# A change to a kernel

A Trainium2 kernel in raw Bass. Each change is traced through the code before it is run; then its result is given, and at the end why.

## The inputs

From the reference program:

~~~python
kernel_name = 'mk_xattn_ffn_d1_seqx_r8_f188b9'
~~~

The reference program's inputs, by name, type and shape:

~~~text
x: float32 [8, 128, 256]
ctx_2048: float32 [8, 128, 256]
L0_xattn_time_decay: float32 [256]
L0_xattn_time_first: float32 [256]
L0_ffn_norm_w: float32 [256]
L0_ffn_gate_w: float32 [32, 256]
L0_ffn_w13: float32 [32, 256, 256]
L0_ffn_w2: float32 [32, 128, 256]
L0_ffn_shared_gate_w: float32 [256, 128]
L0_ffn_shared_up_w: float32 [256, 128]
L0_ffn_shared_down_w: float32 [128, 256]
~~~

## The kernel

This version passes the check below. Parts that the changes do not touch are left out, as marked.

~~~python
import concourse.bass as bass
from concourse import mybir
from contextlib import ExitStack
F32 = mybir.dt.float32
BF16 = mybir.dt.bfloat16
I32 = mybir.dt.int32
U32 = mybir.dt.uint32
ALU = mybir.AluOpType
ACT = mybir.ActivationFunctionType
AX = mybir.AxisListType
P = 128
B, T, C = 8, 128, 256
E, K, F = 32, 4, 128
CAP = 2 * B * T * K // E
HC = C // P
ROWS_E = B * T
LN_EPS, RMS_EPS = 1e-5, 1e-6
EXP_LN = 6
PICKS = B * T * K
RW = C + 2 * K
OUTSIDE = 16384
U_MAX = 60.0
POOL_SUMS = (1, 3, 6)
FIRST = 2
W2L = 4
W13L = 8
EARLY = 8
XB = 6
AHEAD = 2
SHARED_AFTER = 5
YB = 8
def xattn_moe(nc, x, ctx_in, time_decay, time_first, norm_w, gate_w, w13, w2, sh_gate, sh_up, sh_down, out):
    ctx = ExitStack()
    with ctx:
        def sb(name, shape, dt=F32):
            return ctx.enter_context(nc.sbuf_tensor(name, shape, dt))
        def sem(name):
            return ctx.enter_context(nc.semaphore(name))
        rows_in = nc.dram_tensor("rows_in", (E * ROWS_E, RW), F32, kind="Internal").ap()
        rows_out = nc.dram_tensor("rows_out", (PICKS, C), F32, kind="Internal").ap()
        last_rows = nc.dram_tensor("last_rows", (E, C), F32, kind="Internal").ap()
        x_all = sb("x_all", [P, B, C])
        v_all = sb("v_all", [P, B, C])
        base_all = sb("base_all", [P, B, C])
# ... lines 45 to 49 left out
        fits = sb("fits", [P, B, K])
        last_all = sb("last_all", [P, B * K], I32)
        late_all = sb("late_all", [P, B * K], I32)
        big = sb("big", [P, E], I32)
        slot_max = sb("slot_max", [P, 1])
        slot_top = sb("slot_top", [P, 1])
        overflow = sb("overflow", [P, 1], I32)
# ... lines 57 to 63 left out
        td, tf, nw = (cols6[:, HC * m:HC * (m + 1)] for m in range(3))
# ... lines 65 to 84 left out
        S = sb("S", [P, 2, 2, HC, T])
        ND = sb("ND", [P, 2, 2, HC, T])
        ln_den = sb("ln_den", [P, 2, HC, T])
        R0 = sb("R0", [P, 2, HC, T])
        DR = sb("DR", [P, 2, HC, T])
        R = sb("R", [P, 2, HC, T])
        Y = sb("Y", [P, 2, HC, T])
# ... lines 92 to 111 left out
        slots = sb("slots", [P, 2, E])
        picked = sb("picked", [P, 2, K, E])
        last_idx = sb("last_idx", [P, 2], I32)
        late_row = sb("late_row", [P, C])
        w13_all = sb("w13_all", [P, E, HC, 2, F])
        w13_flat = w13_all[:, :, :, :, :].rearrange("p e h a f -> p (e h a f)")
        w2_all = sb("w2_all", [P, E, C])
        xg = [sb(f"xg{q}", [P, 2, RW]) for q in range(XB)]
        own = sb("own", [P, E, 2, K])
        owned = sb("owned", [P, E, 2])
        pick_idx = sb("pick_idx", [P, E, 2], I32)
        xT = sb("xT", [P, 2, HC, CAP])
        zeros = xT[:, :, :, :].rearrange("p j h s -> p (j h s)")[:, 0:2 * RW]
        sg = sb("sg", [P, 2, CAP])
        act_t = sb("act_t", [P, 2, CAP])
        sg_all = sb("sg_all", [P, B, T])
        yo = [home[:, 2 * q:2 * q + 2, :] for home in (v_all, x_all) for q in range(YB // 2)]
        G = w13_flat[:, 0:B * K * C].rearrange("p (b k c) -> p b k c", b=B, k=K)
        at = B * K * C
        res = w13_flat[:, at:at + B * C].rearrange("p (b c) -> p b c", b=B)
# ... lines 132 to 135 left out
        bank = [ctx.enter_context(nc.psum_tensor(f"bank{i}", [P, 512], F32)) for i in range(8)]
        XT = [bank[j][:, :].rearrange("p (a h t) -> p a h t", a=2, h=HC) for j in range(2)]
        YT = [bank[2 + j][:, 0:C] for j in range(2)]
        NT = [bank[4 + j][:, 0:C].rearrange("p (h t) -> p h t", h=HC) for j in range(2)]
        LG = bank[6][:, 0:E]
        PO = bank[6][:, 64:64 + E]
        TOT = bank[6][:, 128:128 + E]
        SGU = bank[7][:, 0:2 * T].rearrange("p (a t) -> p a t", a=2)
        GWT = bank[7][:, 320:320 + HC * E].rearrange("p (h e) -> p h e", h=HC)
        COLT = bank[7][:, 256:256 + 3 * HC]
        FX = [bank[j][:, :].rearrange("p (h s) -> p h s", h=HC) for j in range(2)]
        FG = [bank[2 + j][:, :].rearrange("p (a s) -> p a s", a=2) for j in range(2)]
        FY = [bank[4 + j][:, :].rearrange("p (a c) -> p a c", a=2) for j in range(2)]
        names = """held_pool colT_ready cols6_done x0_in x1_in v0_in v1_in col_in gw_in sh_in sdn_in zero_set consts ident_set tri_set
            st1_done mv1_done low_done ve1_done rstd1_done nb1_done decay_e tf_clamped cols_done decay_done gwT_ready gwT_done
            ek_ready ekv_ready xt_ready col0_done scan_done nd_done ln_ready r0_ready dr_done recip_done y_ready yt_ready x1_ready st2_done
            mv2_done ve2_done rs2_done nm2_done one_rs2_done nb2_done n_ready base_ready nt_ready hT_ready lg_ready
            top_ready idx_done expert_ready nmax_done ew_ready rsum_done w_done tagged onehot_done mask_ready
            pos_ready slots_done picked_done slot_ready own_done owned_done pick_ready fits_done last_all_done last_set slot_max_done slot_top_done overflow_done fixed pickno_ready
            gu_ready gu_done sh_s sh_a tot_ready big_done beyond_done sh_y sh_b f_xt f_x f_g f_s f_a f_y f_yo tail_part res_ready weighted pool_part_done pool_res_ready""".split()
        s = {n: sem(n) for n in names}
        scattered = [sem(f"scattered{b}") for b in range(B)]
        w13_in = [sem(f"w13_in{g}") for g in range(W13L)]
        w2_in = [sem(f"w2_in{g}") for g in range(W2L)]
        xg_in = [sem(f"xg_in{q}") for q in range(XB)]
        row_out = [sem(f"row_out{q}") for q in range(YB)]
        gathered = [sem(f"gathered{b}") for b in range(B + 1)]
        last_stored = [sem(f"last_stored{q}") for q in range(YB)]
        zeroed = [sem(f"zeroed{a}") for a in range(2)]
        last_in = sem("last_in")
        late_out = sem("late_out")
        out_done = sem("out_done")
        pool_out_done = sem("pool_out_done")
        def run(stages):
            for n in range(min(lag for lag, _ in stages), B + max(lag for lag, _ in stages)):
                for lag, stage in stages:
                    if 0 <= n - lag < B:
                        stage(n - lag, (n - lag) % 2)
        block = ctx.enter_context(nc.Block())
        @block.sync
        def _(sp):
            xv = x.rearrange("b t c -> t b c")
            vv = ctx_in.rearrange("b t c -> t b c")
            for lo, hi, x_in, v_in in ((0, FIRST, "x0_in", "v0_in"), (FIRST, B, "x1_in", "v1_in")):
                sp.dma_start(x_all[:, lo:hi, :], xv[:, lo:hi, :]).then_inc(s[x_in], 16)
                if lo == 0:
                    sp.dma_start(gw[:, :], gate_w).then_inc(s["gw_in"], 16)
                sp.dma_start(v_all[:, lo:hi, :], vv[:, lo:hi, :]).then_inc(s[v_in], 16)
            sp.dma_start(sgu[:, :, 0, :], sh_gate.rearrange("(h p) f -> p h f", p=P)).then_inc(s["sh_in"], 16)
# ... lines 185 to 187 left out
            def load_w13(g):
                sp.dma_start(w13_all[:, g * n:(g + 1) * n].rearrange("p e h a f -> p (e h) (a f)"),
                             w13[g * n:(g + 1) * n].rearrange("e (h p) f -> p (e h) f", p=P)).then_inc(w13_in[g], 16)
            def load_w2(g):
                sp.dma_start(w2_all[:, g * m:(g + 1) * m, :], w2[g * m:(g + 1) * m].rearrange("e p c -> p e c"))\
                    .then_inc(w2_in[g], 16)
            sp.wait_ge(s["zero_set"], 1)
            zv = rows_in.rearrange("(e n) c -> n e c", n=ROWS_E)
            for a in range(2):
                for e in range(0, E, 2):
                    sp.dma_start(zv[a * P:(a + 1) * P, e:e + 2, :],
                                 zeros.rearrange("p (e c) -> p e c", e=2)).then_inc(zeroed[a], 16)
            sp.dma_start(sdn[:, :], sh_down).then_inc(s["sdn_in"], 16)
            for g in range(EARLY):
                load_w13(g)
                if g % 2 == 0:
                    load_w2(g // 2)
            def load_rows(e):
                sp.dma_start(xg[e % XB][:, :, :],
                             rows_in[e * ROWS_E:e * ROWS_E + CAP, :].rearrange("(a p) c -> p a c", p=P))\
                    .then_inc(xg_in[e % XB], 16)
            def store_last(e):
                sp.wait_ge(s["f_yo"], e + 1)
                sp.dma_start(last_rows[e:e + 1, :], yo[e % YB][P - 1:P, 1, :]).then_inc(last_stored[e % YB], 16)
            for b in range(B):
                sp.wait_ge(scattered[b], 16 * K)
            for e in range(XB):
                load_rows(e)
            for e in range(E):
                if e + XB < E:
                    sp.wait_ge(s["f_xt"], e + 1)
                    sp.wait_ge(s["own_done"], e + 1)
                    load_rows(e + XB)
                if e % 2 == 0 and EARLY + e // 2 < W13L:
                    load_w13(EARLY + e // 2)
                    if (EARLY + e // 2) % 2 == 0:
                        load_w2((EARLY + e // 2) // 2)
                if e:
                    store_last(e - 1)
            store_last(E - 1)
            ov = out.rearrange("b t c -> t b c")
            for q in range(YB):
                sp.wait_ge(row_out[q], 32 * E // YB)
            sp.wait_ge(s["fixed"], 1)
            picks = rows_out.rearrange("(b p k) c -> b p k c", b=B, k=K)
            for b in range(B):
                for n, ks in enumerate((slice(0, K),) if b < B - 1 else (slice(0, K // 2), slice(K // 2, K))):
                    sp.dma_start(G[:, b, ks], picks[b, :, ks, :]).then_inc(gathered[b + n], 16)
            mine = [b for b in range(B) if b not in POOL_SUMS]
            for n, b in enumerate(mine):
                sp.wait_ge(s["res_ready"], n + 1)
                sp.dma_start(ov[:, b:b + 1, :], res[:, b:b + 1, :]).then_inc(out_done, 16)
            sp.wait_ge(out_done, 16 * len(mine))
            for q in range(YB):
                sp.wait_ge(last_stored[q], 16 * E // YB)
        @block.gpsimd
        def _(pool):
            pool.memset(zeros, 0.0).then_inc(s["zero_set"], 1)
            pool.memset(ident[:, :], 0.0).then_inc(s["ident_set"], 1)
            pool.memset(tri[:, :], 1.0).then_inc(s["tri_set"], 1)
            pool.memset(ones[:, :], 1.0).then_inc(s["consts"], 1)
            pool.memset(late_row[:, :], 0.0).then_inc(s["consts"], 1)
            pool.memset(neg_half[:, :], -0.5).then_inc(s["consts"], 1)
            for m, (mul, add) in enumerate(((1.0, LN_EPS), (1.0 + RMS_EPS, LN_EPS * RMS_EPS))):
                pool.memset(var_mul[:, m:m + 1], mul).then_inc(s["consts"], 1)
                pool.memset(var_add[:, m:m + 1], add).then_inc(s["consts"], 1)
            pool.iota(iota_e[:, :], [[1, E]], base=1, channel_multiplier=0,
                      allow_small_or_imprecise_dtypes=True).then_inc(s["consts"], 1)
            pool.iota(slot0[:, :], [[ROWS_E, E]], base=0, channel_multiplier=0,
                      allow_small_or_imprecise_dtypes=True).then_inc(s["consts"], 1)
            pool.iota(tags[:, :, K:2 * K], [[T * K, B], [1, K]], base=-OUTSIDE, channel_multiplier=K,
                      allow_small_or_imprecise_dtypes=True).then_inc(s["pickno_ready"], 1)
            pool.wait_ge(s["ident_set"], 1)
            pool.affine_select(out=ident[:, :], in_=ident[:, :], compare_op=ALU.not_equal, fill=1.0, base=0,
                               pattern=[[-1, P]], channel_multiplier=1).then_inc(s["ident_set"], 1)
            pool.wait_ge(s["tri_set"], 1)
            pool.affine_select(out=tri[:, :], in_=tri[:, :], compare_op=ALU.is_gt, fill=0.0, base=0,
                               pattern=[[1, P]], channel_multiplier=-1).then_inc(s["tri_set"], 1)
            pool.wait_ge(s["consts"], 9)
            for n, (lo, hi) in enumerate(((0, FIRST), (FIRST, B))):
                pool.wait_ge(s["mv1_done"], hi)
                pool.tensor_scalar(ve1[:, lo:hi], mv1[:, lo:hi, 1], LN_EPS, 1.0, ALU.add, ALU.mult).then_inc(s["ve1_done"], 1)
                pool.wait_ge(s["ve1_done"], n + 1)
                pool.tensor_tensor(rstd1[:, lo:hi], ve1[:, lo:hi], neg_half[:, lo:hi], ALU.pow).then_inc(s["rstd1_done"], 1)
            def norm_scales(b, j):
                pool.wait_ge(s["ve2_done"], b + 1)
                pool.tensor_tensor(rs2[:, j, :], ve2[:, j, :], neg_half[:, 0:2], ALU.pow).then_inc(s["rs2_done"], 1)
# ... lines 275 to 286 left out
            pool.wait_ge(s["slot_max_done"], 1)
            pool.partition_all_reduce(slot_top[:, :], slot_max[:, :], P, bass.bass_isa.ReduceOp.max).then_inc(s["slot_top_done"], 1)
            def scatter_out(e, q):
                pool.wait_ge(s["pick_ready"], e + 1)
                pool.wait_ge(s["f_yo"], e + 1)
                pool.sem_inc(s["held_pool"], 1)
                for a in range(2):
                    pool.indirect_dma_start(rows_out, bass.IndirectOffsetOnAxis(ap=pick_idx[:, e, a:a + 1], axis=0),
                                            yo[q][:, a, :], None, bounds_check=PICKS - 1, oob_is_err=False)\
                        .then_inc(row_out[q], 16)
            pool.wait_ge(s["overflow_done"], 1)
            pool.wait_ge(s["last_all_done"], 2)
            flag = pool.value_load(overflow[0:1, 0:1], min_val=0, max_val=1)
            for e in range(E):
                scatter_out(e, e % YB)
            with pool.If(flag != 0):
                for q in range(YB):
                    pool.wait_ge(last_stored[q], 16 * E // YB)
                for m in range(B * K):
                    pool.tensor_copy(last_idx[:, 0:1], last_all[:, m:m + 1]).then_inc(s["last_set"], 1)
                    pool.tensor_copy(last_idx[:, 1:2], late_all[:, m:m + 1]).then_inc(s["last_set"], 1)
                    pool.wait_ge(s["last_set"], 2 * m + 2)
                    pool.indirect_dma_start(late_row[:, :], None, last_rows,
                                            bass.IndirectOffsetOnAxis(ap=last_idx[:, 0:1], axis=0),
                                            bounds_check=E - 1, oob_is_err=False).then_inc(last_in, 16)
                    pool.wait_ge(last_in, 16 * (m + 1))
                    pool.indirect_dma_start(rows_out, bass.IndirectOffsetOnAxis(ap=last_idx[:, 1:2], axis=0),
                                            late_row[:, :], None, bounds_check=PICKS - 1, oob_is_err=False)\
# ... lines 315 to 317 left out
            for n, b in enumerate(POOL_SUMS):
                for k in range(K):
                    src = base_all[:, b, :] if k == 0 else pool_part[:, k - 1, :]
                    dst = res[:, b, :] if k == K - 1 else pool_part[:, k, :]
                    pool.wait_ge(s["weighted"], K * n + k + 1)
                    if k:
                        pool.wait_ge(s["pool_part_done"], (K - 1) * n + k)
                    pool.tensor_tensor(dst, G[:, b, k, :], src, ALU.add)\
                        .then_inc(s["pool_res_ready" if k == K - 1 else "pool_part_done"], 1)
        @block.scalar
        def _(act):
# ... lines 329 to 346 left out
            def exp_k(b, j):
                act.wait_ge(s["nb1_done"], 1 if b < FIRST else 2)
                if b >= 2:
                    act.wait_ge(s["xt_ready"], b - 1)
                act.activation(ek[:, j, :], x_all[:, bass.ds(b, 1), :].rearrange("p o c -> p (o c)"), ACT.Exp,
                               bias=nb1[:, bass.ds(b, 1)], scale=rstd1[:, bass.ds(b, 1)]).then_inc(s["ek_ready"], 1)
# ... lines 353 to 374 left out
            def normed(b, j):
                act.wait_ge(s["nb2_done"], b + 1)
                act.activation(n_row[:, b, 0:C], x1[:, j, :], ACT.Identity, bias=nb2[:, j, 1:2],
                               scale=rs2[:, j, 1:2]).then_inc(s["n_ready"], 1)
            def base(b, j):
                act.wait_ge(s["one_rs2_done"], b + 1)
                act.activation(base_all[:, bass.ds(b, 1), :].rearrange("p o c -> p (o c)"), x1[:, j, :], ACT.Identity,
                               bias=nb2[:, j, 0:1], scale=one_rs2[:, j, :]).then_inc(s["base_ready"], 1)
            def normed_T(b, j):
                act.wait_ge(s["nt_ready"], b + 1)
                if b >= 2:
                    act.wait_ge(s["gu_ready"], b - 1)
                for h in range(HC):
                    act.activation(hT[:, j, h, :], NT[j][:, h, :], ACT.Copy, scale=nw[:, h:h + 1]).then_inc(s["hT_ready"], 1)
            def negative_max(b, j):
                act.wait_ge(s["top_ready"], b + 1)
                if b >= 2:
                    act.wait_ge(s["ew_ready"], b - 1)
                act.activation(nmax[:, j, :], top8[:, j, 0:1], ACT.Copy, scale=-1.0).then_inc(s["nmax_done"], 1)
            def pick_weights(b, j):
                act.wait_ge(s["nmax_done"], b + 1)
                act.activation(ew[:, b, :], top8[:, j, 0:K], ACT.Exp, bias=nmax[:, j, :],
                               accum_out=esum[:, b:b + 1]).then_inc(s["ew_ready"], 1)
            def tag_rows(b, j):
                act.wait_ge(s["expert_ready"], b + 1)
                act.activation(n_row[:, b, C:RW], tags[:, b, :], ACT.Copy).then_inc(s["tagged"], 1)
            def shared_to_sbuf(b, j):
                act.wait_ge(s["gu_ready"], b + 1)
                act.activation(gu_all[:, :, b, :], SGU, ACT.Copy).then_inc(s["gu_done"], 1)
            run([(-2, exp_k), (3, negative_max), (2, shifts), (2, normed), (3, pick_weights), (0, first_reciprocal),
                 (2, normed_T), (3, shared_to_sbuf), (3, tag_rows), (2, base)])
            act.wait_ge(s["gu_done"], B)
            act.activation(sg_all[:, :, :], gu_all[:, 0], ACT.Silu).then_inc(s["sh_s"], 1)
            def rows_to_sbuf(e, j):
                act.wait_ge(s["f_xt"], e + 1)
                act.wait_ge(s["f_g"], e - 1) if e >= 2 else None
                for h in range(HC):
                    act.activation(xT[:, j, h, :], FX[j][:, h, :], ACT.Copy, scale=nw[:, h:h + 1]).then_inc(s["f_x"], 1)
            def silu(e, j):
                act.wait_ge(s["f_g"], e + 1)
                act.wait_ge(s["f_a"], e - 1) if e >= 2 else None
                act.activation(sg[:, j, :], FG[j][:, 0, :], ACT.Silu).then_inc(s["f_s"], 1)
            rows_to_sbuf(0, 0)
            for e in range(E):
                if e < E - 1:
                    rows_to_sbuf(e + 1, (e + 1) % 2)
                silu(e, e % 2)
            act.wait_ge(s["sh_b"], B // 2)
            act.wait_ge(s["w_done"], 1)
            for b in POOL_SUMS:
                act.wait_ge(gathered[b], 16)
                for k in range(K):
                    act.activation(G[:, b, k, :], G[:, b, k, :], ACT.Copy, scale=w_all[:, b, k:k + 1])\
                        .then_inc(s["weighted"], 1)
            ov = out.rearrange("b t c -> t b c")
            for n, b in enumerate(POOL_SUMS):
                act.wait_ge(s["pool_res_ready"], n + 1)
                act.dma_start(ov[:, b:b + 1, :], res[:, b:b + 1, :]).then_inc(pool_out_done, 16)
            act.wait_ge(pool_out_done, 16 * len(POOL_SUMS))
        @block.vector
        def _(dve):
            def first_shift(n, lo, hi):
                dve.wait_ge(s["mv1_done"], hi)
                dve.wait_ge(s["rstd1_done"], n + 1)
                dve.scalar_tensor_tensor(out=nb1[:, lo:hi], in0=mv1[:, lo:hi, 0], scalar=-1.0, in1=rstd1[:, lo:hi],
                                         op0=ALU.mult, op1=ALU.mult).then_inc(s["nb1_done"], 1)
            def first_stats(lo, hi):
                for b in range(lo, hi):
                    dve.bn_stats(st1[:, b, :], x_all[:, b, :]).then_inc(s["st1_done"], 1)
                dve.wait_ge(s["st1_done"], hi)
                for b in range(lo, hi):
                    dve.bn_aggr(mv1[:, b, :], st1[:, b, :]).then_inc(s["mv1_done"], 1)
            dve.wait_ge(s["x0_in"], 16)
            first_stats(0, FIRST)
            dve.wait_ge(s["cols6_done"], 1)
            dve.tensor_scalar(tfc[:, :], tf, U_MAX, -U_MAX, ALU.min, ALU.max).then_inc(s["tf_clamped"], 1)
            dve.wait_ge(s["tf_clamped"], 1)
            dve.tensor_scalar(low[:, :], tfc[:, :], 0.0, -1.0, ALU.max, ALU.mult).then_inc(s["low_done"], 1)
            first_shift(0, 0, FIRST)
            dve.wait_ge(s["cols_done"], 1)
# ... lines 455 to 457 left out
            dve.memset(decay[:, :, :, 0:1], 0.0).then_inc(s["decay_done"], 1)
            dve.wait_ge(s["decay_done"], HC + 1)
            dve.wait_ge(s["cols_done"], 4)
            dve.wait_ge(s["consts"], 9)
            def others_stats(b, j):
                if b == 0:
                    dve.wait_ge(s["x1_in"], 16)
                    first_stats(FIRST, B)
            def others_shift(b, j):
                if b == 0:
                    first_shift(1, FIRST, B)
            def times_v(b, j):
                if b in (0, FIRST):
                    dve.wait_ge(s["v1_in" if b else "v0_in"], 16)
                dve.wait_ge(s["ek_ready"], b + 1)
                dve.tensor_tensor(ekv[:, j, :], ek[:, j, :], v_all[:, b, :], ALU.mult).then_inc(s["ekv_ready"], 1)
            def scan(b, j):
                dve.wait_ge(s["xt_ready"], b + 1)
                if b >= 2:
                    dve.wait_ge(s["nd_done"], HC * (b - 1))
                dve.tensor_tensor_scan(S[:, j].rearrange("p a h t -> p (a h t)"),
                                       decay[:, :, :, :].rearrange("p a h t -> p (a h t)"),
                                       XT[j].rearrange("p a h t -> p (a h t)"), 0.0, ALU.mult, ALU.add)\
                    .then_inc(s["scan_done"], 1)
# ... lines 482 to 491 left out
            def newton_product(b, j):
                dve.wait_ge(s["r0_ready"], HC * (b + 1))
                dve.wait_ge(s["nd_done"], HC * (b + 1))
                if b >= 2:
                    dve.wait_ge(s["recip_done"], b - 1)
                dve.scalar_tensor_tensor(out=DR[:, j], in0=ND[:, j, 0], scalar=-1.0, in1=R0[:, j],
                                         op0=ALU.mult, op1=ALU.mult).then_inc(s["dr_done"], 1)
            def newton_step(b, j):
                dve.wait_ge(s["dr_done"], b + 1)
                if b >= 2:
                    dve.wait_ge(s["y_ready"], b - 1)
                dve.scalar_tensor_tensor(out=R[:, j], in0=DR[:, j], scalar=2.0, in1=R0[:, j],
                                         op0=ALU.add, op1=ALU.mult).then_inc(s["recip_done"], 1)
            def quotient(b, j):
                dve.wait_ge(s["recip_done"], b + 1)
                if b >= 2:
                    dve.wait_ge(s["yt_ready"], b - 1)
                dve.tensor_tensor(Y[:, j], ND[:, j, 1], R[:, j], ALU.mult).then_inc(s["y_ready"], 1)
            def residual(b, j):
                dve.wait_ge(s["yt_ready"], b + 1)
                if b >= 2:
                    dve.wait_ge(s["base_ready"], b - 1)
                dve.tensor_tensor(x1[:, j, :], YT[j], x_all[:, b, :], ALU.add).then_inc(s["x1_ready"], 1)
            def stats(b, j):
                dve.wait_ge(s["x1_ready"], b + 1)
                dve.bn_stats(st2[:, j, :], x1[:, j, :]).then_inc(s["st2_done"], 1)
            def mean_var(b, j):
                dve.wait_ge(s["st2_done"], b + 1)
                if b >= 2:
                    dve.wait_ge(s["nm2_done"], b - 1)
                    dve.wait_ge(s["ve2_done"], b - 1)
                dve.bn_aggr(mv2[:, j, :], st2[:, j, :]).then_inc(s["mv2_done"], 1)
            def variances(b, j):
                dve.wait_ge(s["mv2_done"], b + 1)
                if b >= 2:
                    dve.wait_ge(s["rs2_done"], b - 1)
                dve.scalar_tensor_tensor(out=ve2[:, j, :], in0=var_mul[:, :], scalar=mv2[:, j, 1:2], in1=var_add[:, :],
                                         op0=ALU.mult, op1=ALU.add).then_inc(s["ve2_done"], 1)
            def top_logits(b, j):
                dve.wait_ge(s["lg_ready"], b + 1)
                if b >= 2:
                    dve.wait_ge(s["nmax_done"], b - 1)
                    dve.wait_ge(s["ew_ready"], b - 1)
                dve.max(top8[:, j, :], LG).then_inc(s["top_ready"], 1)
            def top_experts(b, j):
                dve.wait_ge(s["top_ready"], b + 1)
                dve.max_index(idx8[:, j, :], top8[:, j, :], LG).then_inc(s["idx_done"], 1)
            def expert_tags(b, j):
                dve.wait_ge(s["idx_done"], b + 1)
                dve.tensor_scalar(tags[:, b, 0:K], idx8[:, j, 0:K], 1.0, None, ALU.add).then_inc(s["expert_ready"], 1)
            def one_hot(b, j):
                dve.wait_ge(s["expert_ready"], b + 1)
                dve.tensor_tensor(onehot[:, j, :, :], iota_e[:, :].unsqueeze(1).to_broadcast([P, K, E]),
                                  tags[:, b, 0:K].unsqueeze(2).to_broadcast([P, K, E]), ALU.is_equal)\
                    .then_inc(s["onehot_done"], 1)
            def picks_mask(b, j):
                dve.wait_ge(s["onehot_done"], b + 1)
                with nc.allow_low_precision("zeros and ones"):
                    dve.tensor_reduce(mask[:, b, :], onehot[:, j, :, :].rearrange("p k e -> p e k"), AX.X, ALU.add)\
                        .then_inc(s["mask_ready"], 1)
            def next_slots(b, j):
                dve.wait_ge(s["pos_ready"], b + 1)
                dve.tensor_tensor(slots[:, j, :], PO, slot0[:, :], ALU.add).then_inc(s["slots_done"], 1)
            def picked_slots(b, j):
                dve.wait_ge(s["slots_done"], b + 1)
                dve.tensor_tensor(picked[:, j], onehot[:, j, :, :], slots[:, j, :].unsqueeze(1).to_broadcast([P, K, E]),
                                  ALU.mult).then_inc(s["picked_done"], 1)
            def slot_numbers(b, j):
                dve.wait_ge(s["picked_done"], b + 1)
                with nc.allow_low_precision("row numbers are whole numbers below 2^15"):
                    dve.tensor_reduce(slot_all[:, b, :], picked[:, j], AX.X, ALU.add).then_inc(s["slot_ready"], 1)
            run([(0, scan), (3, top_logits), (0, num_den), (3, top_experts), (1, newton_product), (3, expert_tags),
                 (1, newton_step), (3, one_hot), (1, quotient), (3, picks_mask), (-1, times_v), (-1, others_stats), (0, others_shift), (1, residual),
                 (3, next_slots), (1, stats), (3, picked_slots), (1, mean_var), (3, slot_numbers), (1, variances)])
            dve.wait_ge(s["sh_s"], 1)
            dve.tensor_tensor(sg_all[:, :, :], sg_all[:, :, :], gu_all[:, 1], ALU.mult).then_inc(s["sh_a"], 1)
            dve.wait_ge(s["tot_ready"], 1)
            dve.tensor_scalar(big[:, :], TOT, CAP / 2 + 0.5, None, ALU.is_gt).then_inc(s["big_done"], 1)
            for c in range(B // 2):
                dve.wait_ge(s["sh_y"], c + 1)
                dve.wait_ge(s["base_ready"], 2 * c + 2)
                dve.tensor_tensor(base_all[:, 2 * c:2 * c + 2, :], base_all[:, 2 * c:2 * c + 2, :], FY[c % 2],
                                  ALU.add).then_inc(s["sh_b"], 1)
            dve.wait_ge(s["ew_ready"], B)
            dve.reciprocal(rsum[:, :], esum[:, :]).then_inc(s["rsum_done"], 1)
# ... lines 577 to 582 left out
            dve.scalar_tensor_tensor(out=beyond[:, :, :], in0=tags[:, :, 0:K], scalar=float(-ROWS_E),
                                     in1=slot_all[:, :, :], op0=ALU.mult, op1=ALU.add).then_inc(s["beyond_done"], 1)
            dve.wait_ge(s["beyond_done"], 1)
            dve.tensor_reduce(slot_max[:, :], beyond[:, :, :].rearrange("p b k -> p (b k)"), AX.X, ALU.max)\
                .then_inc(s["slot_max_done"], 1)
# ... lines 588 to 598 left out
            def picks_of_slots(e):
                rows = xg[e % XB]
                dve.wait_ge(xg_in[e % XB], 16 * (e // XB + 1))
                dve.scalar_tensor_tensor(out=own[:, e], in0=rows[:, :, C:C + K], scalar=iota_e[:, e:e + 1],
                                         in1=rows[:, :, C + K:RW], op0=ALU.is_equal, op1=ALU.mult)\
                    .then_inc(s["own_done"], 1)
                dve.wait_ge(s["own_done"], e + 1)
                dve.tensor_reduce(owned[:, e], own[:, e], AX.X, ALU.add).then_inc(s["owned_done"], 1)
                dve.wait_ge(s["owned_done"], e + 1)
                dve.tensor_scalar(pick_idx[:, e, :], owned[:, e], float(OUTSIDE), None, ALU.add)\
                    .then_inc(s["pick_ready"], 1)
            def gated(e, j):
                dve.wait_ge(s["f_s"], e + 1)
                dve.wait_ge(s["f_y"], e - 1) if e >= 2 else None
                dve.tensor_tensor(act_t[:, j, :], sg[:, j, :], FG[j][:, 1, :], ALU.mult).then_inc(s["f_a"], 1)
            def rows_out_to_sbuf(e, q, n):
                dve.wait_ge(s["f_y"], e + 1)
                if e >= YB:
                    dve.wait_ge(row_out[q], 32 * n)
                    dve.wait_ge(last_stored[q], 16 * n)
                dve.tensor_copy(yo[q], FY[q % 2]).then_inc(s["f_yo"], 1)
            for e in range(AHEAD):
                picks_of_slots(e)
# ... lines 622 to 627 left out
            rows_out_to_sbuf(E - 1, YB - 1, E // YB - 1)
            dve.wait_ge(s["sh_b"], B // 2)
            dve.wait_ge(s["w_done"], 1)
            mine = [b for b in range(B) if b not in POOL_SUMS]
            for n, b in enumerate(mine):
                dve.wait_ge(gathered[b], 16)
                for k in range(K):
                    src = base_all[:, b, :] if k == 0 else part[:, n % 2, k - 1, :]
                    dst = res[:, b, :] if k == K - 1 else part[:, n % 2, k, :]
                    if k:
                        dve.wait_ge(s["tail_part"], (K - 1) * n + k)
                    if b == B - 1 and k == K // 2:
                        dve.wait_ge(gathered[B], 16)
                    dve.scalar_tensor_tensor(out=dst, in0=G[:, b, k, :], scalar=w_all[:, b, k:k + 1], in1=src,
                                             op0=ALU.mult, op1=ALU.add)\
                        .then_inc(s["res_ready" if k == K - 1 else "tail_part"], 1)
        @block.tensor
        def _(pe):
            pe.wait_ge(s["ident_set"], 2)
            pe.wait_ge(s["col_in"], 48)
            nc.tensor.transpose(COLT, rows6[:, :], ident[0:3 * HC, 0:3 * HC]).then_inc(s["colT_ready"], 1)
            pe.wait_ge(s["gw_in"], 16)
            pe.wait_ge(s["cols6_done"], 1)
            for h in range(HC):
                last = nc.tensor.transpose(GWT[:, h, :], gw[:, h * P:(h + 1) * P], ident[0:E, 0:E])
            last.then_inc(s["gwT_ready"], 1)
            pe.wait_ge(s["gwT_done"], 1)
            pe.wait_ge(s["tri_set"], 2)
            pe.wait_ge(s["consts"], 9)
            def to_channels(b, j):
                pe.wait_ge(s["ekv_ready"], b + 1)
                if b >= 2:
                    pe.wait_ge(s["nd_done"], 2 * b - 2)
                    pe.wait_ge(s["col0_done"], b - 1)
                for a, src in enumerate((ek, ekv)):
                    for h in range(HC):
                        last = nc.tensor.transpose(XT[j][:, a, h, :], src[:, j, h * P:(h + 1) * P], ident[:, :])
                last.then_inc(s["xt_ready"], 1)
            def to_tokens(b, j):
                pe.wait_ge(s["y_ready"], b + 1)
                if b >= 2:
                    pe.wait_ge(s["x1_ready"], b - 1)
                for h in range(HC):
                    last = nc.tensor.transpose(YT[j][:, h * P:(h + 1) * P], Y[:, j, h, :], ident[:, :])
                last.then_inc(s["yt_ready"], 1)
            def normed_to_channels(b, j):
                pe.wait_ge(s["n_ready"], b + 1)
                if b >= 2:
                    pe.wait_ge(s["hT_ready"], HC * (b - 1))
                for h in range(HC):
                    last = nc.tensor.transpose(NT[j][:, h, :], n_row[:, b, h * P:(h + 1) * P], ident[:, :])
                last.then_inc(s["nt_ready"], 1)
# ... lines 680 to 707 left out
            for b in range(B):
                last = nc.tensor.matmul(TOT, ones[:, :], mask[:, b, :], start=(b == 0), stop=(b == B - 1))
            last.then_inc(s["tot_ready"], 1)
            pe.wait_ge(s["sh_a"], 1)
            pe.wait_ge(scattered[SHARED_AFTER], 16 * K)
            pe.wait_ge(s["sdn_in"], 16)
            for c in range(B // 2):
                if c >= 2:
                    pe.wait_ge(s["sh_b"], c - 1)
                for a in range(2):
                    last = nc.tensor.matmul(FY[c % 2][:, a, :], sg_all[:, 2 * c + a, :], sdn[:, :], start=True, stop=True)
                last.then_inc(s["sh_y"], 1)
            for j in range(2):
                for a in range(2):
                    nc.tensor.matmul(FG[j][:, a, :], sg_all[:, a, :], sdn[:, :], start=True, stop=True)
            pe.wait_ge(s["nd_done"], 2 * B)
            pe.wait_ge(s["big_done"], 1)
            def rows_to_channels(e, j):
                pe.wait_ge(xg_in[e % XB], 16 * (e // XB + 1))
                if e >= 2:
                    pe.wait_ge(s["f_x"], 2 * e - 2)
                for h in range(HC):
                    for a in range(2):
                        last = nc.tensor.transpose(FX[j][:, h, a * P:(a + 1) * P], xg[e % XB][:, a, h * P:(h + 1) * P],
                                                   ident[:, :])
                last.then_inc(s["f_xt"], 1)
            def gate_up_half(e, j, a, cols):
                for h in range(HC):
                    last = nc.tensor.matmul(FG[j][:, a, cols], w13_all[:, e, h, a, :], xT[:, j, h, cols],
                                            start=(h == 0), stop=(h == HC - 1))
                return last
            def gate_up(e, j, second):
                pe.wait_ge(w13_in[e // (E // W13L)], 16)
                pe.wait_ge(s["f_x"], 2 * e + 2)
                if e >= 2:
                    pe.wait_ge(s["f_a"], e - 1)
                with pe.If(second != 0):
                    for a in range(2):
                        gate_up_half(e, j, a, slice(P, 2 * P))
                for a in range(2):
                    last = gate_up_half(e, j, a, slice(0, P))
                last.then_inc(s["f_g"], 1)
            def down_half(e, j, a):
                return nc.tensor.matmul(FY[j][:, a, :], act_t[:, j, a * P:(a + 1) * P], w2_all[:, e, :],
                                        start=True, stop=True)
            def down(e, j, second):
                pe.wait_ge(w2_in[e // (E // W2L)], 16)
                pe.wait_ge(s["f_a"], e + 1)
                if e >= 2:
                    pe.wait_ge(s["f_yo"], e - 1)
                with pe.If(second != 0):
                    down_half(e, j, 1)
                down_half(e, j, 0).then_inc(s["f_y"], 1)
            second = {}
            rows_to_channels(0, 0)
            for e in range(E + 1):
                if e + 1 < E:
                    rows_to_channels(e + 1, (e + 1) % 2)
                if e < E:
                    second[e] = pe.value_load(big[0:1, e:e + 1], min_val=0, max_val=1)
                    gate_up(e, e % 2, second[e])
                if e:
                    down(e - 1, (e - 1) % 2, second.pop(e - 1))
_INS = ['x', 'ctx_2048', 'L0_xattn_time_decay', 'L0_xattn_time_first', 'L0_ffn_norm_w', 'L0_ffn_gate_w',
        'L0_ffn_w13', 'L0_ffn_w2', 'L0_ffn_shared_gate_w', 'L0_ffn_shared_up_w', 'L0_ffn_shared_down_w']
def kernel(**inputs):
    import numpy as _np
    import concourse.bacc as _bacc
    from concourse import mybir as _mybir
    from concourse.bass_utils import run_bass_kernel_spmd as _run
    nc = _bacc.Bacc("TRN2", target_bir_lowering=False, num_devices=1)
    arrays, args = {}, []
    for name in _INS:
        a = _np.ascontiguousarray(inputs[name])
        arrays[f"in_{name}_dram"] = a
        args.append(nc.dram_tensor(f"in_{name}_dram", a.shape, _mybir.dt.from_np(a.dtype), kind="ExternalInput").ap())
    args.append(nc.dram_tensor("out_dram", (B, T, C), _mybir.dt.float32, kind="ExternalOutput").ap())
    xattn_moe(nc, *args)
    r = _run(nc, [arrays], core_ids=[0])
    return r.results[0]["out_dram"]
~~~

## The check

Each version is built for the chip and then run in the instruction-level simulator with its race detector on. The run must end, and the outputs must be finite and agree with the reference within bounds. A version can fail by a data race, a semaphore race, a deadlock, NaN or inf, wrong values, a read of memory that it has not written, or a refusal by the build. The simulator fills memory that was never written with NaN and refuses most reads of bytes that still belong to an earlier tile.

## Change 1, to the kernel above

~~~diff
--- before.py
+++ after.py
@@ -27,6 +27,7 @@
 EARLY = 8
 XB = 6
 AHEAD = 2
+BITS = 16
 SHARED_AFTER = 5
 YB = 8
 def xattn_moe(nc, x, ctx_in, time_decay, time_first, norm_w, gate_w, w13, w2, sh_gate, sh_up, sh_down, out):
@@ -38,7 +39,7 @@
             return ctx.enter_context(nc.semaphore(name))
         rows_in = nc.dram_tensor("rows_in", (E * ROWS_E, RW), F32, kind="Internal").ap()
         rows_out = nc.dram_tensor("rows_out", (PICKS, C), F32, kind="Internal").ap()
-        last_rows = nc.dram_tensor("last_rows", (E, C), F32, kind="Internal").ap()
+        last_picks = nc.dram_tensor("last_picks", (E, 1), I32, kind="Internal").ap()
         x_all = sb("x_all", [P, B, C])
         v_all = sb("v_all", [P, B, C])
         base_all = sb("base_all", [P, B, C])
@@ -50,7 +51,9 @@
         fits = sb("fits", [P, B, K])
         last_all = sb("last_all", [P, B * K], I32)
         late_all = sb("late_all", [P, B * K], I32)
-        big = sb("big", [P, E], I32)
+        halves = sb("halves", [P, E])
+        bit = sb("bit", [P, E])
+        big = sb("big", [P, E // BITS], I32)
         slot_max = sb("slot_max", [P, 1])
         slot_top = sb("slot_top", [P, 1])
         overflow = sb("overflow", [P, 1], I32)
@@ -113,6 +116,7 @@
         picked = sb("picked", [P, 2, K, E])
         last_idx = sb("last_idx", [P, 2], I32)
         late_row = sb("late_row", [P, C])
+        late_pick = sb("late_pick", [P, 1], I32)
         w13_all = sb("w13_all", [P, E, HC, 2, F])
         w13_flat = w13_all[:, :, :, :, :].rearrange("p e h a f -> p (e h a f)")
         w2_all = sb("w2_all", [P, E, C])
@@ -146,13 +150,13 @@
         FX = [bank[j][:, :].rearrange("p (h s) -> p h s", h=HC) for j in range(2)]
         FG = [bank[2 + j][:, :].rearrange("p (a s) -> p a s", a=2) for j in range(2)]
         FY = [bank[4 + j][:, :].rearrange("p (a c) -> p a c", a=2) for j in range(2)]
-        names = """held_pool colT_ready cols6_done x0_in x1_in v0_in v1_in col_in gw_in sh_in sdn_in zero_set consts ident_set tri_set
+        names = """colT_ready cols6_done x0_in x1_in v0_in v1_in col_in gw_in sh_in sdn_in zero_set consts ident_set tri_set
             st1_done mv1_done low_done ve1_done rstd1_done nb1_done decay_e tf_clamped cols_done decay_done gwT_ready gwT_done
             ek_ready ekv_ready xt_ready col0_done scan_done nd_done ln_ready r0_ready dr_done recip_done y_ready yt_ready x1_ready st2_done
             mv2_done ve2_done rs2_done nm2_done one_rs2_done nb2_done n_ready base_ready nt_ready hT_ready lg_ready
             top_ready idx_done expert_ready nmax_done ew_ready rsum_done w_done tagged onehot_done mask_ready
             pos_ready slots_done picked_done slot_ready own_done owned_done pick_ready fits_done last_all_done last_set slot_max_done slot_top_done overflow_done fixed pickno_ready
-            gu_ready gu_done sh_s sh_a tot_ready big_done beyond_done sh_y sh_b f_xt f_x f_g f_s f_a f_y f_yo tail_part res_ready weighted pool_part_done pool_res_ready""".split()
+            gu_ready gu_done sh_s sh_a tot_ready big_done bit_set halves_done beyond_done sh_y sh_b f_xt f_x f_g f_s f_a f_y f_yo tail_part res_ready weighted pool_part_done pool_res_ready""".split()
         s = {n: sem(n) for n in names}
         scattered = [sem(f"scattered{b}") for b in range(B)]
         w13_in = [sem(f"w13_in{g}") for g in range(W13L)]
@@ -160,7 +164,8 @@
         xg_in = [sem(f"xg_in{q}") for q in range(XB)]
         row_out = [sem(f"row_out{q}") for q in range(YB)]
         gathered = [sem(f"gathered{b}") for b in range(B + 1)]
-        last_stored = [sem(f"last_stored{q}") for q in range(YB)]
+        last_stored = sem("last_stored")
+        last_known = sem("last_known")
         zeroed = [sem(f"zeroed{a}") for a in range(2)]
         last_in = sem("last_in")
         late_out = sem("late_out")
@@ -206,9 +211,6 @@
                 sp.dma_start(xg[e % XB][:, :, :],
                              rows_in[e * ROWS_E:e * ROWS_E + CAP, :].rearrange("(a p) c -> p a c", p=P))\
                     .then_inc(xg_in[e % XB], 16)
-            def store_last(e):
-                sp.wait_ge(s["f_yo"], e + 1)
-                sp.dma_start(last_rows[e:e + 1, :], yo[e % YB][P - 1:P, 1, :]).then_inc(last_stored[e % YB], 16)
             for b in range(B):
                 sp.wait_ge(scattered[b], 16 * K)
             for e in range(XB):
@@ -222,9 +224,8 @@
                     load_w13(EARLY + e // 2)
                     if (EARLY + e // 2) % 2 == 0:
                         load_w2((EARLY + e // 2) // 2)
-                if e:
-                    store_last(e - 1)
-            store_last(E - 1)
+            sp.wait_ge(s["pick_ready"], E)
+            sp.dma_start(last_picks.rearrange("e o -> o e"), pick_idx[P - 1:P, :, 1]).then_inc(last_stored, 16)
             ov = out.rearrange("b t c -> t b c")
             for q in range(YB):
                 sp.wait_ge(row_out[q], 32 * E // YB)
@@ -238,8 +239,7 @@
                 sp.wait_ge(s["res_ready"], n + 1)
                 sp.dma_start(ov[:, b:b + 1, :], res[:, b:b + 1, :]).then_inc(out_done, 16)
             sp.wait_ge(out_done, 16 * len(mine))
-            for q in range(YB):
-                sp.wait_ge(last_stored[q], 16 * E // YB)
+            sp.wait_ge(last_stored, 16)
         @block.gpsimd
         def _(pool):
             pool.memset(zeros, 0.0).then_inc(s["zero_set"], 1)
@@ -247,6 +247,7 @@
             pool.memset(tri[:, :], 1.0).then_inc(s["tri_set"], 1)
             pool.memset(ones[:, :], 1.0).then_inc(s["consts"], 1)
             pool.memset(late_row[:, :], 0.0).then_inc(s["consts"], 1)
+            pool.memset(late_pick[:, :], 0).then_inc(s["consts"], 1)
             pool.memset(neg_half[:, :], -0.5).then_inc(s["consts"], 1)
             for m, (mul, add) in enumerate(((1.0, LN_EPS), (1.0 + RMS_EPS, LN_EPS * RMS_EPS))):
                 pool.memset(var_mul[:, m:m + 1], mul).then_inc(s["consts"], 1)
@@ -263,7 +264,12 @@
             pool.wait_ge(s["tri_set"], 1)
             pool.affine_select(out=tri[:, :], in_=tri[:, :], compare_op=ALU.is_gt, fill=0.0, base=0,
                                pattern=[[1, P]], channel_multiplier=-1).then_inc(s["tri_set"], 1)
-            pool.wait_ge(s["consts"], 9)
+            pool.memset(bit[:, :], 1.0).then_inc(s["bit_set"], 1)
+            for i in range(4):
+                odd = bit[:, :].rearrange("p (g o n) -> p g o n", o=2, n=1 << i)[:, :, 1, :]
+                pool.wait_ge(s["bit_set"], i + 1)
+                pool.tensor_scalar(odd, odd, float(1 << (1 << i)), None, ALU.mult).then_inc(s["bit_set"], 1)
+            pool.wait_ge(s["consts"], 10)
             for n, (lo, hi) in enumerate(((0, FIRST), (FIRST, B))):
                 pool.wait_ge(s["mv1_done"], hi)
                 pool.tensor_scalar(ve1[:, lo:hi], mv1[:, lo:hi, 1], LN_EPS, 1.0, ALU.add, ALU.mult).then_inc(s["ve1_done"], 1)
@@ -287,9 +293,7 @@
             pool.wait_ge(s["slot_max_done"], 1)
             pool.partition_all_reduce(slot_top[:, :], slot_max[:, :], P, bass.bass_isa.ReduceOp.max).then_inc(s["slot_top_done"], 1)
             def scatter_out(e, q):
-                pool.wait_ge(s["pick_ready"], e + 1)
                 pool.wait_ge(s["f_yo"], e + 1)
-                pool.sem_inc(s["held_pool"], 1)
                 for a in range(2):
                     pool.indirect_dma_start(rows_out, bass.IndirectOffsetOnAxis(ap=pick_idx[:, e, a:a + 1], axis=0),
                                             yo[q][:, a, :], None, bounds_check=PICKS - 1, oob_is_err=False)\
@@ -300,15 +304,20 @@
             for e in range(E):
                 scatter_out(e, e % YB)
             with pool.If(flag != 0):
+                pool.wait_ge(last_stored, 16)
                 for q in range(YB):
-                    pool.wait_ge(last_stored[q], 16 * E // YB)
+                    pool.wait_ge(row_out[q], 32 * E // YB)
                 for m in range(B * K):
                     pool.tensor_copy(last_idx[:, 0:1], last_all[:, m:m + 1]).then_inc(s["last_set"], 1)
                     pool.tensor_copy(last_idx[:, 1:2], late_all[:, m:m + 1]).then_inc(s["last_set"], 1)
                     pool.wait_ge(s["last_set"], 2 * m + 2)
-                    pool.indirect_dma_start(late_row[:, :], None, last_rows,
+                    pool.indirect_dma_start(late_pick[:, :], None, last_picks,
                                             bass.IndirectOffsetOnAxis(ap=last_idx[:, 0:1], axis=0),
-                                            bounds_check=E - 1, oob_is_err=False).then_inc(last_in, 16)
+                                            bounds_check=E - 1, oob_is_err=False).then_inc(last_known, 16)
+                    pool.wait_ge(last_known, 16 * (m + 1))
+                    pool.indirect_dma_start(late_row[:, :], None, rows_out,
+                                            bass.IndirectOffsetOnAxis(ap=late_pick[:, :], axis=0),
+                                            bounds_check=PICKS - 1, oob_is_err=False).then_inc(last_in, 16)
                     pool.wait_ge(last_in, 16 * (m + 1))
                     pool.indirect_dma_start(rows_out, bass.IndirectOffsetOnAxis(ap=last_idx[:, 1:2], axis=0),
                                             late_row[:, :], None, bounds_check=PICKS - 1, oob_is_err=False)\
@@ -407,12 +416,11 @@
             act.activation(sg_all[:, :, :], gu_all[:, 0], ACT.Silu).then_inc(s["sh_s"], 1)
             def rows_to_sbuf(e, j):
                 act.wait_ge(s["f_xt"], e + 1)
-                act.wait_ge(s["f_g"], e - 1) if e >= 2 else None
-                for h in range(HC):
-                    act.activation(xT[:, j, h, :], FX[j][:, h, :], ACT.Copy, scale=nw[:, h:h + 1]).then_inc(s["f_x"], 1)
+                for h in range(HC):
+                    last = act.activation(xT[:, j, h, :], FX[j][:, h, :], ACT.Copy, scale=nw[:, h:h + 1])
+                last.then_inc(s["f_x"], 1)
             def silu(e, j):
                 act.wait_ge(s["f_g"], e + 1)
-                act.wait_ge(s["f_a"], e - 1) if e >= 2 else None
                 act.activation(sg[:, j, :], FG[j][:, 0, :], ACT.Silu).then_inc(s["f_s"], 1)
             rows_to_sbuf(0, 0)
             for e in range(E):
@@ -458,7 +466,7 @@
             dve.memset(decay[:, :, :, 0:1], 0.0).then_inc(s["decay_done"], 1)
             dve.wait_ge(s["decay_done"], HC + 1)
             dve.wait_ge(s["cols_done"], 4)
-            dve.wait_ge(s["consts"], 9)
+            dve.wait_ge(s["consts"], 10)
             def others_stats(b, j):
                 if b == 0:
                     dve.wait_ge(s["x1_in"], 16)
@@ -566,7 +574,13 @@
             dve.wait_ge(s["sh_s"], 1)
             dve.tensor_tensor(sg_all[:, :, :], sg_all[:, :, :], gu_all[:, 1], ALU.mult).then_inc(s["sh_a"], 1)
             dve.wait_ge(s["tot_ready"], 1)
-            dve.tensor_scalar(big[:, :], TOT, CAP / 2 + 0.5, None, ALU.is_gt).then_inc(s["big_done"], 1)
+            dve.wait_ge(s["bit_set"], 5)
+            dve.scalar_tensor_tensor(out=halves[:, :], in0=TOT, scalar=CAP / 2 + 0.5, in1=bit[:, :], op0=ALU.is_gt,
+                                     op1=ALU.mult).then_inc(s["halves_done"], 1)
+            dve.wait_ge(s["halves_done"], 1)
+            with nc.allow_low_precision("sums of different powers of two below 2^16"):
+                dve.tensor_reduce(big[:, :], halves[:, :].rearrange("p (g n) -> p g n", n=BITS), AX.X, ALU.add)\
+                    .then_inc(s["big_done"], 1)
             for c in range(B // 2):
                 dve.wait_ge(s["sh_y"], c + 1)
                 dve.wait_ge(s["base_ready"], 2 * c + 2)
@@ -609,13 +623,11 @@
                     .then_inc(s["pick_ready"], 1)
             def gated(e, j):
                 dve.wait_ge(s["f_s"], e + 1)
-                dve.wait_ge(s["f_y"], e - 1) if e >= 2 else None
                 dve.tensor_tensor(act_t[:, j, :], sg[:, j, :], FG[j][:, 1, :], ALU.mult).then_inc(s["f_a"], 1)
             def rows_out_to_sbuf(e, q, n):
                 dve.wait_ge(s["f_y"], e + 1)
-                if e >= YB:
+                if n:
                     dve.wait_ge(row_out[q], 32 * n)
-                    dve.wait_ge(last_stored[q], 16 * n)
                 dve.tensor_copy(yo[q], FY[q % 2]).then_inc(s["f_yo"], 1)
             for e in range(AHEAD):
                 picks_of_slots(e)
@@ -653,7 +665,7 @@
             last.then_inc(s["gwT_ready"], 1)
             pe.wait_ge(s["gwT_done"], 1)
             pe.wait_ge(s["tri_set"], 2)
-            pe.wait_ge(s["consts"], 9)
+            pe.wait_ge(s["consts"], 10)
             def to_channels(b, j):
                 pe.wait_ge(s["ekv_ready"], b + 1)
                 if b >= 2:
@@ -724,50 +736,46 @@
             pe.wait_ge(s["big_done"], 1)
             def rows_to_channels(e, j):
                 pe.wait_ge(xg_in[e % XB], 16 * (e // XB + 1))
-                if e >= 2:
-                    pe.wait_ge(s["f_x"], 2 * e - 2)
                 for h in range(HC):
                     for a in range(2):
                         last = nc.tensor.transpose(FX[j][:, h, a * P:(a + 1) * P], xg[e % XB][:, a, h * P:(h + 1) * P],
                                                    ident[:, :])
                 last.then_inc(s["f_xt"], 1)
-            def gate_up_half(e, j, a, cols):
-                for h in range(HC):
-                    last = nc.tensor.matmul(FG[j][:, a, cols], w13_all[:, e, h, a, :], xT[:, j, h, cols],
-                                            start=(h == 0), stop=(h == HC - 1))
-                return last
+            def gate_up_slots(e, j, slots):
+                for a in range(2):
+                    for h in range(HC):
+                        last = nc.tensor.matmul(FG[j][:, a, 0:slots], w13_all[:, e, h, a, :], xT[:, j, h, 0:slots],
+                                                start=(h == 0), stop=(h == HC - 1))
+                last.then_inc(s["f_g"], 1)
             def gate_up(e, j, second):
-                pe.wait_ge(w13_in[e // (E // W13L)], 16)
-                pe.wait_ge(s["f_x"], 2 * e + 2)
-                if e >= 2:
-                    pe.wait_ge(s["f_a"], e - 1)
+                if e % (E // W13L) == 0:
+                    pe.wait_ge(w13_in[e // (E // W13L)], 16)
+                pe.wait_ge(s["f_x"], e + 1)
                 with pe.If(second != 0):
-                    for a in range(2):
-                        gate_up_half(e, j, a, slice(P, 2 * P))
-                for a in range(2):
-                    last = gate_up_half(e, j, a, slice(0, P))
-                last.then_inc(s["f_g"], 1)
+                    gate_up_slots(e, j, CAP)
+                with pe.Else():
+                    gate_up_slots(e, j, P)
             def down_half(e, j, a):
                 return nc.tensor.matmul(FY[j][:, a, :], act_t[:, j, a * P:(a + 1) * P], w2_all[:, e, :],
                                         start=True, stop=True)
             def down(e, j, second):
-                pe.wait_ge(w2_in[e // (E // W2L)], 16)
+                if e % (E // W2L) == 0:
+                    pe.wait_ge(w2_in[e // (E // W2L)], 16)
                 pe.wait_ge(s["f_a"], e + 1)
-                if e >= 2:
-                    pe.wait_ge(s["f_yo"], e - 1)
                 with pe.If(second != 0):
                     down_half(e, j, 1)
                 down_half(e, j, 0).then_inc(s["f_y"], 1)
-            second = {}
+            flags = [pe.value_load(big[0:1, g:g + 1], min_val=0, max_val=(1 << BITS) - 1) for g in range(E // BITS)]
+            def second(e):
+                return flags[e // BITS] & (1 << e % BITS)
             rows_to_channels(0, 0)
             for e in range(E + 1):
                 if e + 1 < E:
                     rows_to_channels(e + 1, (e + 1) % 2)
                 if e < E:
-                    second[e] = pe.value_load(big[0:1, e:e + 1], min_val=0, max_val=1)
-                    gate_up(e, e % 2, second[e])
+                    gate_up(e, e % 2, second(e))
                 if e:
-                    down(e - 1, (e - 1) % 2, second.pop(e - 1))
+                    down(e - 1, (e - 1) % 2, second(e - 1))
 _INS = ['x', 'ctx_2048', 'L0_xattn_time_decay', 'L0_xattn_time_first', 'L0_ffn_norm_w', 'L0_ffn_gate_w',
         'L0_ffn_w13', 'L0_ffn_w2', 'L0_ffn_shared_gate_w', 'L0_ffn_shared_up_w', 'L0_ffn_shared_down_w']
 def kernel(**inputs):
~~~

### Trace

1. The hunks in diff order.
 - `BITS = 16`; DRAM `last_rows` [32,256] becomes `last_picks` [32,1] I32.
 - New SBUF `halves`, `bit` [128,32] F32 and `late_pick` [128,1] I32; `big` shrinks to [128,2].
 - Semaphores: `held_pool` goes; `bit_set`, `halves_done`, `last_known` come; `last_stored` becomes one semaphore.
 - SP: `store_last` goes; one DMA of `pick_idx[P-1:P,:,1]` comes.
 - Pool: a tenth `consts` increment, the `bit` construction, `scatter_out` loses its `pick_ready` wait, and the overflow branch gathers twice.
 - ACT: one `f_x` per expert; the `f_g` and `f_a` waits go.
 - DVE: `big` is packed; the `f_y` and `last_stored` waits go; the guard becomes `if n`.
 - PE: the `f_x`, `f_a` and `f_yo` waits go, weight waits run once per group, `gate_up` uses If/Else, and flags are bits of two registers.

2. `consts`. The increments are ones, late_row, late_pick, neg_half, two `var_mul`, two `var_add`, iota_e and slot0: 1+1+1+1+2+2+1+1 = 10. Printed waits on Pool, DVE and PE ask for 10. ACT lines 329 to 346 are not printed, so any wait there is not judged.

3. `bit`. The memset brings `bit_set` to 1. For i=0, n=1 the view is 16 groups and odd entries are multiplied by 2; i=1, n=2 multiplies by 4; i=2, n=4 by 16; i=3, n=8 by 256 over 2 groups. Entry 5 becomes 2·16 = 32 = 2^5, entry 15 becomes 2·4·16·256 = 2^15, and entry 16 stays 1. Each in-place trip waits `bit_set >= i+1`, and the total is 5, which DVE awaits. Every operand is SBUF, so Pool may touch it.

4. `halves` and `big`. `scalar_tensor_tensor` takes TOT from PSUM bank 6 and `bit` from SBUF. Are two PSUM inputs used? Only one is. TOT is awaited by `tot_ready`. The reduction of [128,2,16] over X gives [128,2], after `halves_done`, under `allow_low_precision`. The largest sum is 65535, below 2^24, so fp32 and the I32 output are exact. PE waits `big_done` before both `value_load` calls, whose maximum is 65535. `1 << e % BITS` parses as 1 << (e % 16): expert 17 tests bit 1 of flag 1, as intended.

5. FX without `f_x >= 2e-2`. PE order is rtc(0); rtc(1), gate_up(0); rtc(2), gate_up(1), down(0); rtc(3), gate_up(2), down(1). Does rtc(2) overwrite bank 0 too early? gate_up(0) before it waits `f_x >= 1`, which the second activation of rows_to_sbuf(0) sets. rtc(31) follows gate_up(29), which waited for 30. What of the first activation, now without an increment? ACT is strict FIFO in the Trainium skill's PSUM page, so the second one's completion stands after the first. The bank is free, and gate_up reads both halves of `xT` written.

6. `xT[j]` without `f_g >= e-1`. ACT runs rts(0), rts(1), silu(0), rts(2), silu(1). rts(2) follows silu(0), which waited `f_g >= 1`; rts(31) follows silu(29), which waited for 30. gate_up(e-2) has therefore read its columns.

7. FG and `sg`. gate_up(2) overwrites bank 2, read by silu(0) and gated(0). Before it PE runs down(0), which waits `f_a >= 1`; gated(0) itself waits `f_s >= 1`. The last case, gate_up(31), follows down(29) with `f_a >= 30`. silu(2) overwriting `sg[0]` waits `f_g >= 3`, issued after that same down(0). Both removed `f_a` waits are implied.

8. `act_t[j]` without `f_y >= e-1`. gated(2) waits `f_s >= 3`, hence `f_g >= 3`. gate_up(2) comes after down(0) on PE, and the TensorE page states that matmuls start and complete in program order. The reads of `act_t[0]` have ended.

9. FY without `f_yo >= e-1`. down(2) writes bank 4, read by the copy of rows_out_to_sbuf(0). It waits `f_a >= 3`, set by gated(2) on DVE. Does that copy precede gated(2)? Lines 622 to 627 hold the loop and are not printed; the only printed trip is `rows_out_to_sbuf(E - 1, ...)` after the loop. That trailing call suggests copy e-1 within trip e, placing copy 0 before gated(2). DVE is FIFO, so `f_a` would cover it. The tie itself cannot be quoted.

10. `scatter_out` without `pick_ready`. It now waits `f_yo >= e+1` only. For e=0 and 1, `picks_of_slots` runs before the loop under `AHEAD`, ahead of any copy on FIFO DVE. Later trips depend on the same unprinted loop, where `AHEAD` points to two trips' lead. Within the pick chain, own_done and owned_done waits remain.

11. `yo`. With `store_last` gone, only the two scatters read a slot. For e=8 the copy waits `row_out[0] >= 32`, both scatters of expert 0; expert 31 has n=3 and waits 96. `if n` equals `e >= 8` if n is e // YB.

12. If/Else. Each path issues one `f_g` increment, so the count stays e+1. With 256 columns, group a=0 finishes before a=1 starts in the same bank, so `first_mm` of a=1 destroys no open sum. With 128 columns silu still reads 256; PE filled all of FG beforehand by the `sg_all` matmuls. down reads 128 to 255 only when the bit is set.

13. Weight waits. E // W13L = 4 and E // W2L = 8; the wait at e=0, 4, ... and e=0, 8, ... precedes the rest of its group on PE. SP issues all eight w13 loads early.

14. `last_picks`. SP waits `pick_ready >= 32`, then copies [1,32] with 8-byte source steps within partition 127 into 32 words. The DMA page makes a strided last dimension one descriptor per element: slow, and 32 is far below 65,535. `last_stored` reaches 16 and is awaited at the end. There is no cycle, since picks need nothing that SP issues after this wait.

15. Overflow branch. It waits `last_stored` and every `row_out[q] >= 128`, so `rows_out` holds every direct pick. Slot 255 of an overflowing expert is full, so its pick lies below 4096 and `rows_out` at that number holds exactly the row `last_rows` kept. Does an idle lane read unwritten memory? It starts at pick 0, whose first-token position is early, and its scatter index should be out of range. `last_known` and `last_in` order both gathers. The end of the scatter is in lines 315 to 317, not printed.

16. Weighing. The removed waits whose lines are printed follow from others still present. The riskiest new access is down(e) over FY, held by `pe.wait_ge(s["f_a"], e + 1)` with DVE FIFO order; next are the strided `pick_idx` DMA and the register `&` with `pe.Else()`, which no printed line refutes. No fault has been established, so the forecast is a pass, with the remaining weight on a race or a refusal.

Verdict before the run: it passes the check (chance of passing: 77 in 100).

### Result

The version was refused by the build.

~~~text
ValueError: Your last dimension for pick_idx ap.ap=[[64, 1], [2, 32]] isn't contiguous! This results in O(n) DMAs for 1 element each. Fix or silence with `dma_start(..., allow_slow_non_contiguous=True)` or `with nc.allow_non_contiguous_dma(reason=...)`, which add [1, 1] padding
  line 793, in kernel: xattn_moe(nc, *args)
  line 180, in xattn_moe: @block.sync
  line 228, in _: sp.dma_start(last_picks.rearrange("e o -> o e"), pick_idx[P - 1:P, :, 1]).then_inc(last_stored, 16)
~~~

## Trying a fix

The message names `pick_idx[P - 1:P, :, 1]` with ap=[[64, 1], [2, 32]]. `pick_idx` is [P, E, 2], so a partition's row is 64 words. Fixing the last index at 1 leaves one partition and 32 words that lie 2 words apart. The build refuses that last dimension as 32 one-element transfers. The change's new SP `dma_start` into `last_picks` sets it off; step 14 saw the stride but took it as merely slow. This repair is to supply a contiguous run without silencing the check. Copying both picks of every expert makes the source 64 adjacent words; `last_picks` then needs two columns, and the overflow gather takes column 1. This leaves the DVE writes and the output scatters of `pick_idx` as they are. The other printed DMAs of the change have no such stride.

~~~diff
--- before.py
+++ after.py
@@ -40,5 +40,5 @@
         rows_in = nc.dram_tensor("rows_in", (E * ROWS_E, RW), F32, kind="Internal").ap()
         rows_out = nc.dram_tensor("rows_out", (PICKS, C), F32, kind="Internal").ap()
-        last_picks = nc.dram_tensor("last_picks", (E, 1), I32, kind="Internal").ap()
+        last_picks = nc.dram_tensor("last_picks", (E, 2), I32, kind="Internal").ap()
         x_all = sb("x_all", [P, B, C])
         v_all = sb("v_all", [P, B, C])
@@ -117,5 +117,5 @@
         last_idx = sb("last_idx", [P, 2], I32)
         late_row = sb("late_row", [P, C])
-        late_pick = sb("late_pick", [P, 1], I32)
+        late_pick = sb("late_pick", [P, 2], I32)
         w13_all = sb("w13_all", [P, E, HC, 2, F])
         w13_flat = w13_all[:, :, :, :, :].rearrange("p e h a f -> p (e h a f)")
@@ -226,5 +226,5 @@
                         load_w2((EARLY + e // 2) // 2)
             sp.wait_ge(s["pick_ready"], E)
-            sp.dma_start(last_picks.rearrange("e o -> o e"), pick_idx[P - 1:P, :, 1]).then_inc(last_stored, 16)
+            sp.dma_start(last_picks.rearrange("(o e) a -> o e a", o=1), pick_idx[P - 1:P, :, :]).then_inc(last_stored, 16)
             ov = out.rearrange("b t c -> t b c")
             for q in range(YB):
@@ -317,5 +317,5 @@
                     pool.wait_ge(last_known, 16 * (m + 1))
                     pool.indirect_dma_start(late_row[:, :], None, rows_out,
-                                            bass.IndirectOffsetOnAxis(ap=late_pick[:, :], axis=0),
+                                            bass.IndirectOffsetOnAxis(ap=late_pick[:, 1:2], axis=0),
                                             bounds_check=PICKS - 1, oob_is_err=False).then_inc(last_in, 16)
                     pool.wait_ge(last_in, 16 * (m + 1))
~~~

Source and destination now both run over 64 adjacent words, so the refused stride is gone. The existing memset covers both columns of `late_pick`, and `pick_ready`, `last_stored` and `last_known` keep their counts. The tile grows by 4 bytes per partition. What remains is what the early refusal may have hidden: the PE's register `&` and `pe.Else()`, the removed waits, and the single `f_x` increment. Those leave a real chance of a second fault, though a pass is likelier. Chance of passing: 75 in 100.

The patched version passed the check.

The patched version passed: the build accepts the contiguous copy, and none of the removed waits, the register `&` or `pe.Else()` brought a failure; it was not run on a chip. The patch cures the refusal and adds no order. It copies 64 words where 32 are used, and a second word in each `late_pick` row. The result does not show whether the inputs entered the overflow branch, which holds the patched gather.

## Why change 1 failed

The deciding rule comes from the message: in a raw Bass kernel such as this one, the builder refuses a `dma_start` whose last dimension is not contiguous unless `allow_slow_non_contiguous=True` or `nc.allow_non_contiguous_dma` is given, and neither stands on or around the printed call. The Trainium skill's DMA page gives the cost of such a dimension and advises making it contiguous.

Before the change, `store_last` copied `yo[e % YB][P - 1:P, 1, :]`. Its integer index stood before the last dimension, so the copy ran over C = 256 adjacent channels.

On a chip. The build refuses this version, so no program exists and nothing reaches a chip.

The trace in hindsight. Step 14 stood on the failing line. It noted the stride, called it "slow", and passed it because 32 is far below 65,535. That limit concerns a DMA that never completes; it was taken as the only test a strided DMA must meet. Whether the builder accepts the pattern was not asked.

The kernel opens `nc.allow_low_precision(...)` around reductions, a hint that the builder may object until told otherwise. Step 16 listed the strided `pick_idx` DMA among the risks but let it go because "no printed line refutes" it.

Step 15 left the idle lanes' scatter index at "should be out of range", which no quoted line shows. The recounts of `consts` at 10 and `bit_set` at 5 hold for the failing version and for the patched version.

To carry over. When a change adds a `dma_start` in raw Bass, write out the last dimension's step and count, above all where an integer index or a rearrangement removes or moves the innermost dimension: a step above 1 with a count above 1 needs a contiguous layout, or the builder's explicit allowance on that call or around it.
